# A change to a kernel

A Trainium2 kernel in Tile for eight cores. Each change is traced through the code before it is run; then its result is given, and at the end why.

## The inputs

From the reference program:

~~~python
kernel_name = 'mk_conv_preact_d1_conv_nhwc256_de0d3d'
~~~

The reference program's inputs, by name, type and shape, before any split over the cores:

~~~text
x: bfloat16 [4, 64, 64, 256]
L0_conv_coarse: bfloat16 [4, 32, 32, 256]
L0_conv_attend_w: bfloat16 [256, 256]
L0_conv_select_w: bfloat16 [256, 256]
L0_conv_offset_w: bfloat16 [512, 512]
L0_conv_om_w: bfloat16 [3, 3, 512, 216]
L0_conv_om_b: bfloat16 [216]
L0_conv_dcn_w: bfloat16 [3, 3, 256, 256]
L0_conv_dcn_b: bfloat16 [256]
~~~

## The kernel

This version passes the check below. Parts that the changes do not touch are left out, as marked.

~~~python
from contextlib import ExitStack
import ml_dtypes
import numpy as np
import concourse.bass as bass
import concourse.tile as tile
from concourse import mybir
from concourse.libnrt import (
    PhysicalAddress,
    get_dma_mask_from_physical,
    logical_to_physical_core_id,
)
BF = mybir.dt.bfloat16
F32 = mybir.dt.float32
U16 = mybir.dt.uint16
ALU = mybir.AluOpType
ACTF = mybir.ActivationFunctionType
PSUM = bass.MemoryType.PSUM
SP = mybir.EngineType.SP
POOL = mybir.EngineType.Pool
H = W = 64
C = 256
NG, NK = 8, 9
GK = NG * NK
HALF_ROWS = 32
TROWS, TCOLS = 50, 42
REACH = 8
WROWS = 24
WIN = WROWS * TCOLS
IDX_MAX = 22 * TCOLS + 40
FCOLS = 66
FMAX = 64 * FCOLS + 64
MAGIC = 12582912.0
NBLK = 8
OMS = 216 // 8
UPC = 6 * 64 + 6 * 32
def input_shard_spec():
    b = ("core_a", "core_b")
    return {
        "x": (b, None, None, None),
        "L0_conv_coarse": (b, None, None, None),
        "L0_conv_om_w": (None, None, None, ("core_a", "core_b", "hbm")),
    }
def _consts():
    bf = ml_dtypes.bfloat16
    p = np.arange(128)
    eye = np.eye(128, dtype=np.float32)
    perm = (p[:, None] == ((p % 8) * 16 + p // 8)[None, :]).astype(np.float32)
    mats = np.concatenate([eye, -TCOLS * perm, -perm, -eye], axis=1).astype(bf)
    hx = np.zeros((32, 64), np.float32)
    for u in range(64):
        i = u // 2
        o = i - 1 if u % 2 == 0 else i + 1
        hx[i, u] += 0.75
        hx[min(max(o, 0), 31), u] += 0.25
    def up_matrix(shift, lo, hi, first):
        m = np.zeros((4, 32, 6, 64), np.float32)
        n = np.zeros((4, 32, 6, 32), np.float32)
        for j in range(6):
# ... lines 59 to 61 left out
            i = u // 2
            o = i - 1 if u % 2 == 0 else i + 1
            if lo == 0:
                o = min(max(o, 0), 31)
            for row, wt in ((i, 0.75), (o, 0.25)):
                m[row - first, :, j, :] += wt * hx
# ... lines 68 to 74 left out
    ups[1, 1] = up_matrix(32 + 27, 0, 64, 28)
    ups = np.concatenate([np.stack([mid, mid])[:, None], ups], axis=1)
    ups = ups.transpose(0, 2, 1, 3).reshape(2, 128, 3 * UPC).astype(bf)
    tab = np.zeros((2, 128, 20), np.float32)
    for h in range(2):
# ... lines 80 to 86 left out
        for blk in range(8):
            rb, s = blk // 2, blk % 2
            start = 32 * h + 8 * rb + ky - REACH
            colbase = -1 if s == 0 else 23
            tab[h, :, 12 + blk] = IDX_MAX - ((63 - start) * TCOLS + 63 - colbase)
    grp = (p[:, None] // 8 == p[None, :] // 8).astype(np.float32) / (8.0 * H * W)
    kc = np.zeros((1, 216), np.float32)
    for ch in range(144):
        k = (ch // 2) % 9
        kc[0, ch] = (k // 3 - 1) if ch % 2 == 0 else (k % 3 - 1)
    hup = np.zeros((4, 32, 3, 2, 4, 32), np.float32)
    for kx in range(3):
# ... lines 99 to 113 left out
def kernel(tc, ins, outs):
    nc = tc.nc
    V, A, P, T, S = nc.vector, nc.scalar, nc.gpsimd, nc.tensor, nc.sync
# ... lines 117 to 128 left out
    recv = nc.dram_tensor("recv", [4, H, W, C], BF, kind="Internal")
    recv_far = nc.dram_tensor("recv_far", [4, H, W, C], BF, kind="Internal")
    iscr = [nc.dram_tensor(f"iscr{b}", [GK, 16, 32], U16, kind="Internal") for b in range(NBLK)]
    spid = S.partition_id()
    h = S.snap(spid % 2)
    with ExitStack() as top:
        const = top.enter_context(tc.tile_pool(name="const", bufs=1))
        wk = top.enter_context(tc.tile_pool(name="wk", bufs=1))
        wp3 = top.enter_context(tc.tile_pool(name="wp3", bufs=1))
        psp = top.enter_context(tc.tile_pool(name="psp", bufs=1, space=PSUM))
        mats = const.tile([128, 512], BF, name="mats")
        ident, mrow, mcol, nident = [mats[:, 128 * i : 128 * i + 128] for i in range(4)]
        tab = const.tile([128, 20], F32, name="tab")
        brow = const.tile([128, 216], BF, name="brow")
        ones = const.tile([128, 128], BF, name="ones")
        dcnb = const.tile([128, 2], BF, name="dcnb")
        sel = const.tile([128, 2, C], BF, name="sel")
        tabs = [
            const.tile([128, TROWS, TCOLS, 2], BF, name="tabL"),
            const.tile([128, TROWS, TCOLS, 2], BF, name="tabR"),
        ]
        Wf = const.tile([128, 2, 8, 2 * 9 * OMS], BF, name="Wf")
        Wd = const.tile([128, 9, 2, C], BF, name="Wd")
        xs = const.tile([128, 3, 2, 2, 34, 32], BF, name="xs")
        cv = const.tile([128, 2, 34, 32], BF, name="cv")
        zs = const.tile([128, 8, 8, 3, OMS], BF, name="zs")
        hup = const.tile([128, 3, 2, 128], BF, name="hup")
        fcx = const.tile([128, 16, C], BF, name="fcx")
        small = const.tile([128, 64], F32, name="small")
        bcast = const.tile([128, 4, 128], BF, name="bcast")
        reach = const.tile([128, 2 * NBLK], F32, name="reach")
        reachs = const.tile([128, 8, 1], F32, name="reachs")
        reach1 = const.tile([128, 1], F32, name="reach1")
        far = const.tile([128, 1], BF, name="far")
        farn = const.tile([128, 1], mybir.dt.int32, name="farn")
        def bank(name="ps"):
            return psp.tile([128, 512], F32, name=name, tag="ps", bufs=3)
        def dpbank():
            return psp.tile([128, 512], F32, name="z", tag="dp", bufs=2)
        def zhalf(q, half, z, eng=A):
            n = 0
            for c in range(2):
                for ky in range(3):
                    l = cv[:, c, 4 * q + ky : 4 * q + ky + 4, :].rearrange("p r c -> p (r c)")
                    w0 = (c * 9 + 3 * ky) * OMS
                    T.matmul(
                        z[:, 0 : 12 * OMS],
                        l,
                        Wf[:, 1, 4 * half : 4 * half + 4, w0 : w0 + 3 * OMS],
                        start=n == 0,
                        stop=n == 5,
                    )
                    n += 1
            (A.copy if eng is A else V.tensor_copy)(zs[:, q, 4 * half : 4 * half + 4].rearrange("p r k m -> p (r k m)"), z[:, 0 : 12 * OMS])
        def zquad(q):
            for half in range(2):
                zhalf(q, half, bank("z"))
        def conv_tile(b, t, om, mid=None):
            rb, s = b // 2, b % 2
            o = om[:, t, 0:216]
# ... lines 189 to 199 left out
        def new_om():
            return psp.tile([128, 2, 256], F32, name="om", tag="om", bufs=2)
        class Prep:
            def __init__(self, b, om, whole=None):
                self.b, self.om, self.whole = b, om, whole
            def farthest(self):
                for i in range(2):
                    past = wk.tile([128, 2, 144], BF, name="past")
                    A.activation(
                        past[:],
                        self.om[:, :, 0:144],
                        ACTF.Relu,
                        bias=small[:, 40:41],
                        scale=1.0 - 2 * i,
                        accum_out=reach[:, 2 * self.b + i : 2 * self.b + i + 1],
                    )
            def coords_u(self, t):
                b, om = self.b, self.om
                rb, s = b // 2, b % 2
                if t == 0:
                    self.u = wk.tile([128, 2, 2, GK], F32, name="u")
                uv = self.u[:].rearrange("p t y (k g) -> p t k g y", g=NG)
                q = om[:, t, 0:144].rearrange("p (g k y) -> p k g y", k=NK, y=2)
                A.activation(uv[:, t, :, :, 0], q[:, :, :, 0], ACTF.Relu, bias=tab[:, 2 * rb + t : 2 * rb + t + 1])
                A.activation(uv[:, t, :, :, 1], q[:, :, :, 1], ACTF.Relu, bias=tab[:, 8 + s : 9 + s])
            def coords_v(self):
                self.v = wk.tile([128, 2, 2, GK], F32, name="v")
                A.activation(self.v[:], self.u[:], ACTF.Relu, bias=small[:, 32:33], scale=-1.0)
                self.m = wk.tile([128, 2, GK], BF, name="m")
                A.activation(
                    self.m[:].rearrange("p t (k g) -> p t k g", g=NG),
                    self.om[:, :, 144:216].rearrange("p t (g k) -> p t k g", k=NK),
                    ACTF.Sigmoid,
                )
            def coords(self):
                self.coords_u(0)
                self.coords_u(1)
                self.coords_v()
            def round(self):
                r = self.r = wk.tile([128, 2, 2, GK], F32, name="r")
                V.tensor_scalar(r[:], self.v[:], -0.5, MAGIC, ALU.add, ALU.add)
                self.nn = wk.tile([128, 2, 2, GK], BF, name="nn")
                A.activation(self.nn[:], r[:], ACTF.Identity, bias=small[:, 33:34])
            def index(self):
                b, nn, row = self.b, self.nn, mrow
                origin, top = tab[0:GK, 12 + b : 13 + b], 35
                if self.whole is not None:
                    row, origin, top = self.whole, small[0:GK, 39:40], 37
                ip = bank("ip")
                for t in range(2):
# ... lines 250 to 252 left out
                sidx = wk.tile([GK, 16, 16], F32, name="sidx")
                A.activation(
                    sidx[:],
                    ip[0:GK, 0:256].rearrange("p (l h) -> p l h", h=16),
                    ACTF.Relu,
                    bias=origin,
                    scale=-1.0,
                )
                self.ixt = wk.tile([GK, 16, 2, 16], U16, name="ixt")
                for y in range(2):
                    A.activation(
                        self.ixt[:, :, y], sidx[:], ACTF.Relu, bias=small[0:GK, top + y : top + y + 1], scale=-1.0
                    )
            def index_store(self, q=S):
                q.dma_start(out=iscr[self.b][:], in_=self.ixt[:].rearrange("e l y i -> e l (y i)"))
            def index_direct(self, n):
                self.ix = wk.tile([128, NK, 32], U16, name="ix", bufs=2)
                for k in range(n):
                    S.dma_start(
                        out=self.ix[:, k, :], in_=self.ixt[NG * k : NG * k + NG].rearrange("g l y i -> g l (y i)")
                    )
            def index_load(self, lo=0):
                if lo == 0:
                    self.ix = wk.tile([128, NK, 32], U16, name="ix", bufs=2)
                S.dma_start(
                    out=self.ix[:, lo:], in_=iscr[self.b][NG * lo :].rearrange("(k g) l i -> (g l) k i", g=NG)
                )
            def frac(self):
                self.fr = wk.tile([128, 2, 2, GK], BF, name="fr")
                V.scalar_tensor_tensor(self.fr[:], self.r[:], -MAGIC, self.v[:], ALU.add, ALU.subtract)
            def wy0(self):
                self.wy = wk.tile([128, 2, 2, GK], BF, name="wy")
                V.tensor_tensor(self.wy[:, :, 0], self.m[:], self.fr[:, :, 0], ALU.mult)
            def wy1(self):
                V.tensor_tensor(self.wy[:, :, 1], self.m[:], self.wy[:, :, 0], ALU.add)
            def w40(self):
                self.w4 = wk.tile([128, 2, 2, 2, GK], BF, name="w4")
                fx = self.fr[:, :, 1].unsqueeze(2).broadcast_to([128, 2, 2, GK])
                V.tensor_tensor(self.w4[:, :, 0], self.wy[:], fx, ALU.mult)
            def w41(self):
                V.tensor_tensor(self.w4[:, :, 1], self.wy[:], self.w4[:, :, 0], ALU.add)
            def weights(self):
                self.frac()
                self.wy0()
                self.wy1()
                self.w40()
                self.w41()
            def weights_t(self, y):
                wp = bank("wp")
                for xx in range(2):
                    for t in range(2):
                        o = wp[0:GK].rearrange("p (n x) -> p n x", x=2)[:, 128 * t : 128 * t + 128, xx]
                        T.matmul(o, self.w4[:, t, xx, y], nident if xx != y else ident, start=True, stop=True)
                return wp
            def weights_c(self, y, wp, copy=A.copy):
                if y == 0:
                    self.wT = wk.tile([GK, 2, 512, 2], BF, name="wT", bufs=2)
                copy(self.wT[:, y], wp[0:GK].unsqueeze(2).broadcast_to([GK, 512, 2]))
            def weights_tc(self, copy=A.copy):
                self.weights_c(0, self.weights_t(0), copy)
                self.weights_c(1, self.weights_t(1))
        def load_x(b):
            for t in range(2):
                r = 8 * (b // 2) + 4 * t
                S.dma_start(
                    out=fcx[:, 2 * b + t, :],
                    in_=x[0, bass.ds(h * 32 + r, 4), 32 * (b % 2) : 32 * (b % 2) + 32, :],
                )
        preps = {}
        w3s = {}
        def new_w3(j):
            w3s[j] = wp3.tile([128, 3, 2048], BF, name="w3", bufs=3)
            return w3s[j]
        def load_w(j, taps=None):
            b, k3 = j // 3, j % 3
            if b >= NBLK:
                return
            w3 = w3s[j] if taps else new_w3(j)
            wT = preps[b].wT
            for kk in taps or range(2 if j in by_pe else 3):
                k = 3 * k3 + kk
                S.dma_start(
                    out=w3[:, kk],
                    in_=wT[NG * k : NG * k + NG]
                    .rearrange("g y n d -> g (y n d)")
                    .unsqueeze(1)
                    .broadcast_to([NG, 16, 2048]),
                )
        by_pe = (14, 15, 17, 18, 19, 20, 21, 22, 23)
        def expand(j, sel=None, kk=2, copy=A.copy):
            if sel is None and j not in by_pe:
                return
            for y in range(2):
                wp = bank("wx")
                l = bcast[0:GK, j % 3 if sel is None else sel, :]
                T.matmul(wp[:], l, preps[j // 3].wT[:, y, 0:512, 0], start=True, stop=True)
                (A.copy if y else copy)(
                    w3s[j][:, kk, 1024 * y : 1024 * y + 1024].rearrange("p (n d) -> p n d", d=2),
                    wp[:].unsqueeze(2).broadcast_to([128, 512, 2]),
                )
        with ExitStack() as st:
            sp = st.enter_context(tc.tile_pool(name="start", bufs=1))
            attw = sp.tile([128, 2, C], BF, name="attw")
            offx = sp.tile([128, 2, 512], BF, name="offx")
            offc = sp.tile([128, 2, 512], BF, name="offc")
            omw = sp.tile([128, 9, 4 * OMS], BF, name="omw")
            wmine = sp.tile([128, 2, 2 * 9 * OMS], BF, name="wmine")
            selT = sp.tile([128, 2, C], BF, name="selT")
            grp = sp.tile([128, 128], F32, name="grp")
            mfb = sp.tile([128, 2], BF, name="mfb")
            part = sp.tile([128, 4], F32, name="part")
            parts = sp.tile([128, 8, 4], F32, name="parts")
            picked = sp.tile([128, 4, 8], F32, name="picked")
            pair = sp.tile([128, 8], F32, name="pair")
            xo = sp.tile([128, 16, 258], BF, name="xo")
            xh = sp.tile([128, C], BF, name="xh")
            sp.tile([128, 2480], BF, name="pad")
            xT = sp.tile([128, 2, 34, W], BF, name="xT")
            dg = sp.tile([128, 2, 128], F32, name="dg")
            AT = sp.tile([128, 4, 512], BF, name="AT")
            sp.tile([128, 2304], BF, name="pad2")
            cg = sp.tile([128, 3, C], BF, name="cg")
            ups = sp.tile([128, 2, UPC], BF, name="ups")
            cgs = {g: cg[:, g, :] for g in range(3)}
            upm = {v: ups[:, v] for v in range(2)}
            manual = tc.manual_schedule(
                engines={mybir.EngineType.PE, mybir.EngineType.DVE, SP, mybir.EngineType.Activation, POOL}
            )
            st.enter_context(manual)
            V.memset(ones[:], 1.0)
            V.memset(brow[:], 0.0)
            V.memset(small[:, 32:33], 65.0)
            V.memset(small[:, 33:34], -MAGIC)
            V.memset(small[:, 40:41], 1.0 - REACH)
            V.memset(small[:, 22:24], -0.5)
            V.memset(small[:, 35:36], float(IDX_MAX))
            V.memset(small[:, 36:37], float(IDX_MAX + TCOLS))
            V.memset(xo[:, :, 0:1], 1.0)
            V.memset(xo[:, :, 257:258], 1.0)
            P.memset(xs[:, 0, :, 0, :, 0:1], 0.0)
            P.memset(xs[:, 2, :, 1, :, 31:32], 0.0)
            P.memset(tabs[0][:, :, 0, :], 0.0)
            P.memset(tabs[1][:, :, 41, :], 0.0)
            offw = ins["L0_conv_offset_w"]
            first_row = [(11, 0), (14, 0), (16, 1), (16, 4), (16, 7), (16, 10), (15, 13), (12, 16), (9, 19)]
            def load_coarse(g):
                mul, off = first_row[g]
                S.dma_start(
                    out=cgs[g],
                    in_=coarse[0, bass.ds(h * mul + off, 4), :, :].rearrange("r w c -> (r w) c"),
                )
            def load_ups(v):
                S.dma_start(
                    out=upm[v],
                    in_=ups_d[bass.ds(h, 1), :, v * UPC : v * UPC + UPC].rearrange("o p n -> (o p) n"),
                )
# ... lines 409 to 415 left out
            for j in range(2):
                S.dma_start(out=xo[:, 8 * j : 8 * j + 8, 1:257], in_=xown[:, 8 * j : 8 * j + 8, :])
            A.activation(small[:, 34:35], small[:, 32:33], ACTF.Sigmoid)
            load_coarse(1)
            load_ups(1)
# ... lines 421 to 436 left out
            for m in range(4):
                ps = bank()
                for f in range(2):
                    T.matmul(ps[:, 0:256], offx[:, f, m:512:4], selT[:, f, :], start=f == 0, stop=f == 1)
                (A.copy if m % 2 else V.tensor_copy)(AT[:, m, 0:256], ps[:, 0:256])
            with tc.collective(replica_groups=group, shared_outs=[Wf[:], parts[:]], sems=3) as wcc:
                for half in range(2):
                    if half == 1:
                        for m in range(4):
                            ps = bank()
# ... lines 447 to 450 left out
                            if m % 2:
                                A.mul(AT[:, m, 256:512], ps[:, 0:256], 2.0)
                            else:
                                V.tensor_scalar(AT[:, m, 256:512], ps[:, 0:256], 2.0, None, ALU.mult)
                    for c in range(2):
                        kt = 2 * half + c
                        ps = bank()
                        for m in range(4):
# ... lines 459 to 464 left out
                            )
                        (A.copy if c else V.tensor_copy)(
                            wmine[:, half, c * 9 * OMS : (c + 1) * 9 * OMS], ps[:, 0 : 9 * OMS]
                        )
                    wcc.remote_dma_broadcast_einops(
                        Wf[:, half], wmine[:, half], remote_sem=wcc.sems[half], repeat="R p f -> S p R f"
                    )
                def table_mm(g, tags=("ps", "ps")):
                    v = {1: 1, 6: 2}.get(g, 0)
                    nr = 6 if g < 8 else 2
                    msk = tab[:, 10:11] if g == 0 else tab[:, 11:12] if g >= 7 else None
                    res = []
                    for c in range(2):
                        ps = psp.tile([128, 512], F32, name="ps", tag=tags[c], bufs={"ps": 3, "dp": 2, "f": 1}[tags[c]])
                        T.matmul(ps[:, 0 : nr * 64], cgs[g][:, c:C:2], upm[v][:, 0 : nr * 64], start=True, stop=True)
                        res.append((6 * g, nr, c, ps[:, 0 : nr * 64].rearrange("p (r w) -> p r w", w=W), msk))
                    return res
                def columns(s, res, eng):
                    for r0, nr, c, psv, msk in res:
                        o = tabs[s][:, r0 : r0 + nr, 1 - s : 42 - s, c]
                        i = psv[:, :, 23 * s : 23 * s + 41]
                        if msk is not None:
                            (eng.mul if eng is A else eng.tensor_scalar_mul)(o, i, msk)
                        else:
                            (eng.copy if eng is A else eng.tensor_copy)(o, i)
                def table(g, eng):
                    res = table_mm(g)
                    columns(0, res, A)
                    columns(1, res, eng)
                def vertical(g, ps=None):
                    v = {1: 1, 6: 2}.get(g, 0)
                    r0 = 6 * g - 8
                    lo = max(-r0, 0)
                    ps = ps or bank()
                    for c in range(2):
                        T.matmul(ps[:, 192 * c : 192 * c + 192], cgs[g][:, c:C:2], upm[v][:, 384:UPC], start=True, stop=True)
                    A.copy(
                        cv[:, :, r0 + lo : r0 + 6, :],
                        ps[:, 0:384].rearrange("p (t r w) -> p t r w", t=2, w=32)[:, :, lo:6, :],
                    )
                gram = [psp.tile([128, 512], F32, name=f"gram{c}", tag="dp", bufs=2) for c in range(2)]
                def stats(t, i, first, last):
                    T.matmul(gram[0][:, 0:129], t[:, i, 1:129], t[:, i, 0:129], start=first, stop=last)
                    T.matmul(gram[1][:, 0:129], t[:, i, 129:257], t[:, i, 129:258], start=first, stop=last)
# ... lines 509 to 515 left out
                for i2 in range(8):
# ... lines 517 to 528 left out
                    for c in range(2):
                        (A.copy if c else V.tensor_copy)(
                            xT[:, c, 4 * i2 + 1 : 4 * i2 + 5, :],
                            ps[:, c * 256 : c * 256 + 256].rearrange("p (r w) -> p r w", w=W),
# ... lines 533 to 537 left out
                for c in range(2):
                    V.tensor_reduce(part[:, 2 + c : 3 + c], dg[:, c], axis=mybir.AxisListType.X, op=ALU.add)
                wcc.remote_dma_broadcast_einops(parts[:], part[:], remote_sem=wcc.sems[2], repeat="R p f -> S p R f")
                vertical(1)
                vertical(2)
                dg2 = sp.tile([128, 2, 128], F32, name="dg")
# ... lines 544 to 552 left out
            S.dma_start(out=bcast[:], in_=bc_d[:, :, :])
            for half in (1, 0):
                wcc.wait_inc(wcc.sems[half], 16, acquire=[Wf[:, half]])
            wcc.wait_inc(wcc.sems[2], 16, acquire=[parts[:]])
            table(0, V)
# ... lines 558 to 567 left out
            )
            V.tensor_reduce(small[:, 0:4], picked[:], axis=mybir.AxisListType.X, op=ALU.add)
            pst = psp.tile([128, 2, C], F32, name="pst", tag="f", bufs=1).rearrange("p t c -> p (t c)")
            T.matmul(pst[:, 0:4], grp[:], small[:, 0:4], start=True, stop=True)
            mg, ex2 = small[:, 4:6], small[:, 6:8]
            zhalf(0, 1, zb[1])
            zhalf(1, 0, zb[2])
            V.tensor_copy(small[:, 4:8], pst[:, 0:4])
            var, rstd, mf, sg = small[:, 8:10], small[:, 10:12], small[:, 12:14], small[:, 14:16]
            sc, nb = small[:, 16:18], small[:, 18:20]
            V.tensor_tensor(var, mg, mg, ALU.mult)
            V.tensor_tensor(var, ex2, var, ALU.subtract)
            V.tensor_scalar(var, var, 1e-5, None, ALU.add)
            P.tensor_tensor(rstd, var, small[:, 22:24], ALU.pow)
            V.scalar_tensor_tensor(mf, small[:, 0:2], 1.0 / (H * W), mg, ALU.mult, ALU.subtract)
            V.tensor_tensor(mfb[:], mf, rstd, ALU.mult)
            for o in range(2):
                for c in range(2):
                    T.matmul(pst[:, 4 + o : 5 + o], attw[:, c, o * 128 : o * 128 + 128], mfb[:, c : c + 1], start=c == 0, stop=c == 1)
            A.activation(sg, pst[:, 4:6], ACTF.Sigmoid)
            zhalf(1, 1, zb[3])
            om0, om1 = new_om(), new_om()
            p0, p1 = preps[0], preps[1] = Prep(0, om0), Prep(1, om1)
            V.scalar_tensor_tensor(sc, sg, 1.0, rstd, ALU.add, ALU.mult)
            V.scalar_tensor_tensor(nb, mg, -1.0, sc, ALU.mult, ALU.mult)
            def normalized(s, c, lo, hi, eng):
                for kx in (1, 0, 2):
                    a = 32 * s + kx - 1
                    a0, a1 = max(a, 0), min(a + 32, 64)
                    o = xs[:, kx, c, s, lo:hi, a0 - a : a1 - a]
                    i = xT[:, c, lo:hi, a0:a1]
                    if eng is A:
                        A.activation(o, i, ACTF.Identity, bias=nb[:, c : c + 1], scale=sc[:, c : c + 1])
                    else:
                        eng.tensor_scalar(o, i, sc[:, c : c + 1], nb[:, c : c + 1], ALU.mult, ALU.add)
                if lo == 0 or hi == 34:
                    row, msk = (0, 10) if lo == 0 else (33, 11)
                    hv = xs[:, :, c, s, row, :]
                    if eng is A:
                        A.mul(hv, hv, tab[:, msk : msk + 1])
                    else:
                        eng.tensor_scalar(hv, hv, tab[:, msk : msk + 1], None, ALU.mult)
            normalized(0, 0, 0, 6, V)
            normalized(0, 1, 0, 6, A)
# ... lines 612 to 622 left out
            t2 = table_mm(2)
            t3 = table_mm(3, ("dp", "dp"))
            columns(1, t2, V)
            p0.coords()
# ... lines 627 to 634 left out
            p0.weights_tc(V.tensor_copy)
            new_w3(0)
            load_w(0, (1, 2))
            expand(0, 3, 0, V.tensor_copy)
            p0.index_load(3)
            load_w(1)
            for g in (3, 4):
                vertical(g, dpbank())
# ... lines 643 to 645 left out
            conv_tile(1, 1, om1)
            V.tensor_copy(small[:, 24:26], dcnb[:])
            p1.coords()
            columns(1, t4, A)
            load_w(2)
        with ExitStack() as st:
            gp = st.enter_context(tc.tile_pool(name="gp", bufs=1, reuse_waits="tile"))
            depth = 3
            def gather(b, k3, whole=None):
                rb, s = b // 2, b % 2
                g3 = gp.tile([128, 3, 2048], BF, name="g3", bufs=depth)
                for kk in range(3):
                    k = 3 * k3 + kk
                    if whole is None:
                        r0 = (8 * rb + k // 3) * TCOLS
                        words = tabs[s][:].rearrange("p r c e -> p (r c e)").bitcast(F32)[:, r0 : r0 + WIN]
                    else:
                        words = whole[:].rearrange("p r c e -> p (r c e)").bitcast(F32)
                    P.indirect_copy(
                        g3[:, kk].bitcast(F32).rearrange("p (n e) -> p n e", e=2),
                        words.rearrange("p (n e) -> p n e", e=2),
                        preps[b].ix[:, k, :],
                        True,
                    )
                return g3
            def blend(g3, w3, mode, then=(), tapwise=False, pool=False):
                then = dict(then)
                s3 = gp.tile([128, 3, 1024], BF, name="s3", bufs=depth)
                def rows(lo, hi, o, eng=V):
                    eng.tensor_tensor(o[:, lo:hi, 0:1024], g3[:, lo:hi, 0:1024], g3[:, lo:hi, 1024:2048], ALU.add)
                for kk in range(3):
                    V.tensor_tensor(g3[:, kk], g3[:, kk], w3[:, kk], ALU.mult)
                    if tapwise:
                        rows(kk, kk + 1, s3)
                    if kk in then:
                        then[kk]()
                if not tapwise:
                    if pool:
                        rows(2, 3, s3, P)
                    rows(0, 2 if mode == 3 or pool else 3, g3 if mode == 2 else s3)
                if 3 in then:
                    then[3]()
                if mode == 2:
                    gv = g3[:, :, 0:1024].rearrange("p k (n x e) -> p k n x e", x=2, e=2)
                    o = s3[:, :, 0:512].rearrange("p k (n e) -> p k n e", e=2)
                    V.tensor_tensor(o, gv[:, :, :, 0], gv[:, :, :, 1], ALU.add)
                n = {1: 2, 2: 1, 3: 2}[mode]
                src = [(s3[:, kk], n) for kk in range(3)]
                if mode == 3:
                    src[2] = (g3[:, 2], 4)
                return src
            def dcn(dp, src, k3):
                for kk in range(3):
                    tap(dp, src[kk], 3 * k3 + kk)
            def tap(dp, src, k, ts=(0, 1)):
                if isinstance(dp, list):
                    for t in ts:
                        pixels(dp[t], src, k, 128 * t, 128 * t + 128)
                else:
                    pixels(dp, src, k, 0, 256)
            def pixels(dp, src, k, lo, hi):
                s, n = src
                px = s[:, 0 : 512 * n].rearrange("p (y n x e) -> p y n x e", y=max(n // 2, 1), n=256, e=2)
                for e in range(2):
                    for half in range(2):
                        for i in range(n):
                            T.matmul(
                                dp[:, half, 0 : hi - lo],
                                Wd[:, k, e, half * 128 : half * 128 + 128],
                                px[:, i // 2, lo:hi, i % 2, e],
                                start=(k + e + half + i == 0),
                                stop=(k == 8 and e == 1 and half == 1 and i == n - 1),
                            )
            def relu(dp, n=C, split=0):
                rr = [wk.tile([128, C], BF, name=f"rr{half}", bufs=2) for half in range(2)]
                for half in range(2):
                    bias = small[:, 24 + half : 25 + half]
                    if split:
                        V.tensor_scalar(rr[half][:, 0:n], dp[:, half, 0:n], bias, 0.0, ALU.add, ALU.max)
                    else:
                        A.activation(rr[half][:, 0:n], dp[:, half, 0:n], ACTF.Relu, bias=bias)
                return rr
            def base(b, f, ts=(0, 1)):
                rb, s = b // 2, b % 2
                for i, t in enumerate(ts):
                    r = 8 * rb + 4 * t + 1
                    for c in range(2):
                        l = xs[:, 1, c, s, r : r + 4, :].rearrange("p r c -> p (r c)")
                        T.matmul(f[:, i], l, sel[:, c, :], start=i + c == 0, stop=False)
                    T.matmul(f[:, i], ident, fcx[:, 2 * b + t, :], start=False, stop=False)
                return f
            def finish(b, f, rr, ts=(0, 1)):
                n = len(ts)
                for i in range(n):
                    for half in range(2):
                        T.matmul(
                            f[:, i, half * 128 : half * 128 + 128],
                            rr[half][:, 128 * i : 128 * i + 128],
                            ident,
                            start=False,
                            stop=i + half == n,
                        )
                A.copy(fcx[:, 2 * b + ts[0] : 2 * b + ts[0] + n], f[:, 0:n])
            def rect(dram, bi, h0, b, ts):
                r, s = 32 * h0 + 8 * (b // 2) + 4 * ts[0], b % 2
                return dram[bi, r : r + 4 * len(ts), 32 * s : 32 * s + 32, :].rearrange(
                    "(t r) w c -> r w t c", t=len(ts)
                )
            def rows_of(dram, b, ts):
                r, s = 8 * (b // 2) + 4 * ts[0], b % 2
                return dram[:].rearrange("b (h r) w c -> (b h) r w c", h=2)[
                    1:8, r : r + 4 * len(ts), 32 * s : 32 * s + 32, :
                ]
            def copy_out(blocks):
                for arm in tc.SwitchCoreId([POOL], n=128):
                    if arm.logical % 8 == 0:
                        for b in blocks:
                            P.dma_start(out=rows_of(out, b, (0, 1)), in_=rows_of(recv, b, (0, 1)))
            def send(cc, j, blocks, late=(), recv=recv, ts=(0, 1)):
                for arm in tc.SwitchCoreId([POOL], n=128):
                    me = arm.logical % 8
                    root = arm.logical - me
                    if me == 0:
                        if j == 0:
                            cc.wait_entry_barrier(synchronizes=[recv[:]])
                        total = sum(
                            bin(get_dma_mask_from_physical(logical_to_physical_core_id(root + q), arm.pa.phys)).count("1")
                            for q in range(1, 8)
                        )
                        if blocks:
                            cc.wait_inc(cc.sems[j], total * len(blocks), acquire=[rows_of(recv, b, ts) for b in blocks])
                        for b in late:
                            P.dma_start(out=rows_of(out, b, ts), in_=rows_of(recv, b, ts))
                        continue
                    phys = logical_to_physical_core_id(root)
                    pa = PhysicalAddress.from_phys(phys)
                    mask = get_dma_mask_from_physical(arm.pa.phys, phys)
                    for b in blocks:
                        cc.remote_dma(
                            rect(recv, me // 2, me % 2, b, ts),
                            fcx[:, 2 * b + ts[0] : 2 * b + ts[-1] + 1, :],
                            remote_sem=cc.sems[j],
                            pid=pa.pnc,
                            routing_id=pa.rid,
                            dma_engine_mask=mask,
                        )
                for b in blocks:
                    for t in ts:
                        r = 8 * (b // 2) + 4 * t
                        S.dma_start(out=out[0, r : r + 4, 32 * (b % 2) : 32 * (b % 2) + 32, :], in_=fcx[:, 2 * b + t, :])
# ... lines 796 to 798 left out
            with tc.collective(replica_groups=group, shared_outs=[recv[:], reachs[:]], sems=10) as cc:
                with tc.manual_schedule(engines=engines):
                    last = None
                    load_x(0)
                    nsent = 0
                    ahead = {}
                    def gathered(b, k3):
                        for j in range(3 * b + k3, min(3 * b + k3 + 3, 3 * NBLK)):
                            if j not in ahead:
                                ahead[j] = gather(j // 3, j % 3)
                        return ahead[3 * b + k3]
                    for b in range(NBLK):
                        dp = psp.tile([128, 2, C], F32, name="dp", tag="dp", bufs=2)
                        if b == NBLK - 1:
                            dp = [dp, psp.tile([128, 2, C], F32, name="dp", tag="dp", bufs=2)]
                        nxt = None
                        prv = preps.get(b + 1)
                        mode = {0: (1, 2, 1), 1: (1, 2, 2), 2: (1, 2, 2), 3: (1, 2, 1), 6: (1, 3, 1)}.get(b, (1, 1, 1))
                        g3 = gathered(b, 0)
                        if b == 0:
                            prv = None
                            s3 = blend(g3, w3s[0], 1, {1: p1.round, 2: p1.weights}, True)
                            om = new_om()
# ... lines 822 to 830 left out
                        def mid():
                            if last:
                                finish(*last)
                            if prv:
                                wps.append(prv.weights_t(0))
                            if b == 0:
                                p1.weights_tc()
                        if b + 2 < NBLK:
                            conv_tile(b + 2, 1, om, mid)
                            nxt = preps[b + 2] = Prep(b + 2, om)
                            nxt.coords()
                        else:
                            mid()
                        if prv:
# ... lines 845 to 850 left out
                        if b == 0:
                            rest = gp.tile([128, 3, 1024], BF, name="s3", bufs=3).rearrange("p a b -> p (a b)")
# ... lines 853 to 855 left out
                            for n, v in enumerate((0, 2)):
                                upm[v] = rest[:, 1024 + n * UPC : 1024 + n * UPC + UPC]
                                load_ups(v)
                        dcn(dp, s3, 0)
                        if b == NBLK - 1:
                            expand(3 * b + 2)
                            fs = [psp.tile([128, 2, C], F32, name="f", tag="f", bufs=1), new_om()]
# ... lines 863 to 869 left out
                        g3 = gathered(b, 1)
                        s3 = blend(g3, w3s[3 * b + 1], mode[1], {3: nxt.round} if nxt and b else {}, b == NBLK - 1)
                        if b == 0:
                            nxt.round()
                        if prv:
                            prv.weights_c(1, wps[1])
                        load_w(3 * b + 3)
                        if b + 4 < 8:
                            zquad(b + 4)
                        if b == 0:
                            dcn(dp, s3, 1)
                        if nxt:
                            nxt.index()
                            nxt.index_store()
                        load_w(3 * b + 4)
                        if nxt:
                            nxt.index_load()
                        if b:
                            dcn(dp, s3, 1)
                        if b == 0:
                            p1.farthest()
                        if nxt:
                            nxt.farthest()
                        if b < 3:
                            table(5 + b, A)
                        if b < 2:
                            vertical(5 + b)
                        if b == 2:
                            table(8, A)
                        expand(3 * b + 3)
                        if b + 3 < NBLK:
                            om = new_om()
                            conv_tile(b + 3, 0, om)
                        if b < NBLK - 1:
                            f = base(b, psp.tile([128, 2, C], F32, name="f", tag="f", bufs=1))
                        g3 = gathered(b, 2)
                        if b == 6:
                            V.tensor_reduce(reach1[:], reach[:], axis=mybir.AxisListType.X, op=ALU.max)
                            cc.remote_dma_broadcast_einops(
                                reachs[:], reach1[:], remote_sem=cc.sems[9], repeat="R p f -> S p R f"
                            )
                        if b == NBLK - 1:
                            break
                        prep = {0: nxt.frac, 1: nxt.wy0, 2: nxt.wy1, 3: nxt.w40} if nxt else {}
                        s3 = blend(g3, w3s[3 * b + 2], mode[2], prep)
                        load_w(3 * b + 5)
                        dcn(dp, s3, 2)
                        last = (b, f, relu(dp))
                        expand(3 * b + 4)
                        if b < NBLK - 2:
                            expand(3 * b + 5)
                    w3 = w3s[23]
                    s3 = gp.tile([128, 3, 1024], BF, name="s3", bufs=depth)
                    for kk in range(2):
                        V.tensor_tensor(g3[:, kk], g3[:, kk], w3[:, kk], ALU.mult)
                        V.tensor_tensor(s3[:, kk], g3[:, kk, 0:1024], g3[:, kk, 1024:2048], ALU.add)
                        tap(dp, (s3[:, kk], 2), 6 + kk)
                    for t in range(2):
                        gv = g3[:, 2].rearrange("p (y n) -> p y n", y=2)[:, :, 512 * t : 512 * t + 512]
                        wv = w3[:, 2].rearrange("p (y n) -> p y n", y=2)[:, :, 512 * t : 512 * t + 512]
                        V.tensor_tensor(gv, gv, wv, ALU.mult)
                        V.tensor_tensor(s3[:, 2, 512 * t : 512 * t + 512], gv[:, 0], gv[:, 1], ALU.add)
                    for t in range(2):
                        tap(dp, (s3[:, 2], 2), 8, (t,))
                    for t in range(2):
                        finish(b, fs[t], relu(dp[t], 128, t), (t,))
                        send(cc, nsent + t, [b], [b], ts=(t,))
                    cc.wait_inc(cc.sems[9], 16, acquire=[reachs[:]])
                    V.tensor_reduce(reach1[:], reachs[:].rearrange("p r o -> p (r o)"), axis=mybir.AxisListType.X, op=ALU.max)
                    V.tensor_scalar(far[:], reach1[:], 0.0, None, ALU.is_gt)
                    ps = bank()
                    T.matmul(ps[:, 0:1], ones[:], far[:], start=True, stop=True)
                    A.copy(farn[:], ps[:, 0:1])
        with ExitStack() as st:
            gp = st.enter_context(tc.tile_pool(name="far", bufs=1))
            depth = 1
            anyfar = nc.values_load(farn[0:1, 0:1], min_val=0, max_val=128)
            with tc.If(anyfar > 0):
                rowf = gp.tile([128, 128], BF, name="rowf")
                tabw = gp.tile([128, FCOLS, FCOLS, 2], BF, name="tabw")
                cgw = gp.tile([128, 12, C], BF, name="cgw")
                upw = gp.tile([128, 3, 384], BF, name="upw")
                V.tensor_scalar(rowf[:], mrow, FCOLS / TCOLS, None, ALU.mult)
                V.memset(small[:, 39:40], 0.0)
                V.memset(small[:, 37:38], float(FMAX))
                V.memset(small[:, 38:39], float(FMAX + FCOLS))
                V.memset(tabw[:, :, 0:66:65, :], 0.0)
                for v, hh in ((0, 0), (1, 0), (2, 1)):
                    S.dma_start(out=upw[:, v], in_=ups_d[hh, :, v * UPC : v * UPC + 384])
                firsts = [0] + list(range(1, 29, 3)) + [28]
                for g, f0 in enumerate(firsts):
                    S.dma_start(out=cgw[:, g], in_=coarse[0, f0 : f0 + 4, :, :].rearrange("r w c -> (r w) c"))
                    v = {0: 1, 11: 2}.get(g, 0)
                    j0, j1, r0 = {0: (2, 6, 0), 11: (4, 6, 64)}.get(g, (0, 6, 2 * f0 + 2))
                    for c in range(2):
                        ps = bank()
                        T.matmul(ps[:, 0:384], cgw[:, g, c:C:2], upw[:, v], start=True, stop=True)
                        V.tensor_copy(
                            tabw[:, r0 : r0 + j1 - j0, 1:65, c],
                            ps[:, 64 * j0 : 64 * j1].rearrange("p (r w) -> p r w", w=W),
                        )
                for b in range(NBLK):
                    om = new_om()
                    conv_tile(b, 0, om)
                    conv_tile(b, 1, om)
                    p = preps[b] = Prep(b, om, rowf[:])
                    p.coords()
                    p.round()
                    p.index()
                    p.index_store()
                    p.index_load()
                    p.weights()
                    p.weights_tc()
                    load_x(b)
                    f = base(b, psp.tile([128, 2, C], F32, name="f", tag="f", bufs=1))
                    dp = psp.tile([128, 2, C], F32, name="dp", tag="dp", bufs=2)
                    for k3 in range(3):
                        load_w(3 * b + k3)
                        dcn(dp, blend(gather(b, k3, tabw), w3s[3 * b + k3], 1), k3)
                    finish(b, f, relu(dp))
                with tc.collective(replica_groups=group, shared_outs=[recv_far[:]], sems=1) as cc:
                    send(cc, 0, list(range(NBLK)), list(range(NBLK)), recv_far)
~~~

## The check

Each version is built for the chip and then run in the instruction-level simulator with its race detector on. The run must end, and the outputs must be finite and agree with the reference within bounds. A version can fail by a data race, a semaphore race, a deadlock, NaN or inf, wrong values, a read of memory that it has not written, or a refusal by the build. The simulator fills memory that was never written with NaN and refuses most reads of bytes that still belong to an earlier tile. Tile gives a tile its slot at its first write; tiles of one tag take their slots in the order in which the code first writes them, while other ready work may be reordered; a deadlock over slots is found when the kernel is built.

## Change 1, to the kernel above

~~~diff
--- before.py
+++ after.py
@@ -338,7 +338,7 @@
                     .unsqueeze(1)
                     .broadcast_to([NG, 16, 2048]),
                 )
-        by_pe = (14, 15, 17, 18, 19, 20, 21, 22, 23)
+        by_pe = (14, 15, 17, 18, 20, 21, 22, 23)
         def expand(j, sel=None, kk=2, copy=A.copy):
             if sel is None and j not in by_pe:
                 return
@@ -718,12 +718,10 @@
                             )
             def relu(dp, n=C, split=0):
                 rr = [wk.tile([128, C], BF, name=f"rr{half}", bufs=2) for half in range(2)]
-                for half in range(2):
-                    bias = small[:, 24 + half : 25 + half]
-                    if split:
-                        V.tensor_scalar(rr[half][:, 0:n], dp[:, half, 0:n], bias, 0.0, ALU.add, ALU.max)
-                    else:
-                        A.activation(rr[half][:, 0:n], dp[:, half, 0:n], ACTF.Relu, bias=bias)
+                if split:
+                    V.tensor_scalar(rr[1][:, 0:n], dp[:, 1, 0:n], small[:, 25:26], 0.0, ALU.add, ALU.max)
+                for half in range(2 - split):
+                    A.activation(rr[half][:, 0:n], dp[:, half, 0:n], ACTF.Relu, bias=small[:, 24 + half : 25 + half])
                 return rr
             def base(b, f, ts=(0, 1)):
                 rb, s = b // 2, b % 2
@@ -984,7 +982,8 @@
                     f = base(b, psp.tile([128, 2, C], F32, name="f", tag="f", bufs=1))
                     dp = psp.tile([128, 2, C], F32, name="dp", tag="dp", bufs=2)
                     for k3 in range(3):
-                        load_w(3 * b + k3)
+                        new_w3(3 * b + k3)
+                        load_w(3 * b + k3, range(3))
                         dcn(dp, blend(gather(b, k3, tabw), w3s[3 * b + k3], 1), k3)
                     finish(b, f, relu(dp))
                 with tc.collective(replica_groups=group, shared_outs=[recv_far[:]], sems=1) as cc:
~~~

### Trace

1. Hunks in diff order.
 - `by_pe` loses 19. This touches `load_w(19)` and `expand(19)`: the `w3` tile of j=19 (tag w3, bufs=3), `preps[6].wT`, and two PSUM tiles of tag "ps".
 - `relu`: with `split` = 1, half 1 goes to V and half 0 now goes to A. With `split` = 0, both halves stay on A. This touches the `rr0`/`rr1` tiles (bufs=2), the `dp` bank and `small[:, 24:26]`.
 - Far path: `load_w(j)` becomes `new_w3(j)` plus `load_w(j, range(3))`. This touches `w3` tap 2 in the `tc.If` block.

2. Who fills tap 2 of w3[19]? Before, `range(2 if j in by_pe else 3)` gave kk 0 and 1, and `expand(19)` wrote `w3s[j][:, 2]`. Now 19 is not in the tuple, so kk = 0, 1, 2 go by DMA, and `expand(19)` returns at `if sel is None and j not in by_pe: return`. Both sites test the same tuple, so no tap is lost or written twice.

3. Are the bytes the same? j=19 gives b=6, k3=1, and for kk=2, k=5. The DMA source is `wT[40:48]`, viewed as 8 x 2048, repeated 16 times: 128 rows of 2048 bf16. The destination `w3[:, 2]` is 128 x 2048. 40+8 = 48 lies within GK = 72. The free length is 2*512*2 = 2048, in y, n, d order. `expand` wrote y at offset 1024*y with n, d inside, which is the same order. `weights_c` fills all of `wT[:, y]` for both y, with the value doubled along d. The layout agrees.

4. Is wT of block 6 written before the DMA is issued? At b=5, `prv` is preps[6]. `prv.weights_c(1, wps[1])` precedes `load_w(3 * b + 3)` = load_w(18), and `load_w(3 * b + 4)` = load_w(19) follows. The y=0 half is placed in or near left-out lines 845 to 850. Taps 0 and 1 of the same call already read both y of that tile, so tap 2 sits behind the same producers. Tile draws the dependency and puts a wait on it.

5. Can the added DMA deadlock on the slot? The three `w3` slots mean j=19 takes the space of j=16. The readers of w3[16] are the multiplies in `blend(g3, w3s[3 * b + 1], ...)` at b=5, coded before load_w(19). SP therefore waits on V work whose own `w3` input was issued earlier on SP. Taps 0 and 1 already wait on this slot; tap 2 adds a transfer behind them and nothing that V's blend(16) needs. The next item, `nxt.index_load()` for block 7, is delayed a little but not blocked. The consumer, the tap-2 multiply of blend 19 at b=6, waits for the third DMA instead of A's copy. No cycle.

6. Does removing two "ps" tiles upset the PSUM ring? `expand(19)` stood at the end of b=5, between `relu(dp)` and `expand(20)`. Each of its banks was written by one matmul and freed by one copy on A. Its removal takes acquisitions away. The tiles held longer are `wps[0]` and `wps[1]`, with at most three banks in the tag. The tiles next in line on PE are those of expand(20), itself short-lived. In earlier trips, such as b=2 (j=10 and j=11), both expand calls return and the ring still proceeds. No holder now waits for a tile that expand(19) used to free.

7. Is `wT` reused too early? It has bufs=2: block 6's slot would next be needed by an eighth block, which in the main loop does not exist. The far path's new wT waits for its readers, the new DMA included.

8. The relu change, by hand. The main-loop call is `relu(dp)`, split = 0: `range(2)`, A with bias columns 24 and 25, as before. The last block's t=0 is `relu(dp[0], 128, 0)`: the same on A with n=128. For t=1, split = 1: V writes `rr[1][:, 0:128]` from `dp[:, 1, 0:128]` with `small[:, 25:26]`; then `range(1)` gives half 0 on A with `small[:, 24:25]`. Each half is written exactly once, and `finish` reads `rr[half][:, 0:128]` only, since n = 1. No unwritten column is read.

9. Operands: V takes a PSUM fp32 tensor, an fp32 pointer scalar and an immediate, writing bf16 to SBUF. A takes PSUM in with a pointer bias. `V.tensor_copy(small[:, 24:26], dcnb[:])` wrote both columns long before. max(x+b, 0) and Relu(x+b) are the same function.

10. Do V and A now collide in one bank? dp[1] is 2*256*4 = 2048 bytes, one bank, with half 0 and half 1 in disjoint columns across all quadrants. The Trainium skill's PSUM page counts read against read between ScalarE and VectorE as a collision, even at disjoint columns. Both go through the same tile `dp[1]`, and Tile orders any same-bank pair of two engines within a tensor. A's read of half 0 thus waits for V's read of half 1. dp[0] is a separate tile, hence another bank. The collision closes on that tracking.

11. Does this new order form a ring? PE: tap 8 for t=0, tap 8 for t=1, finish 0, finish 1. V: multiplies and adds for both t, then relu half 1. A: two relus for t=0, the copy of fs[0] after finish 0, then relu half 0 for t=1 after V. V's relu needs only the taps of dp[1], which PE issues before finish 0. Finish 1 waits for A and V, neither of which needs finish 1 first. Acyclic.

12. The rr slots: the last three makers are b=6, then t=0, then t=1. The third pair needs the b=6 pair released by `finish(*last)`, run in `mid()` early in b=7. That is behind everything here. rr1's first write moves ahead of rr0's, but they are different tags.

13. Far path: `range(3)` is truthy, so `w3 = w3s[j] if taps else new_w3(j)` takes the tile just made, and `for kk in taps or ...` loads 0, 1, 2. j runs 0 to 23 and b at most 7, so there is no early return. Previously by_pe indices left tap 2 unfilled here, as no expand is called; now all three taps are written before `blend` multiplies them. One tile per j, first written by its DMA, with 3 slots released by the blend's multiplies in code order: no slot cycle. No new space is taken.

14. Weighing: no fault was found in any hunk. The riskiest new access is A's read of half 0 of dp[1] beside V's read of half 1 in the same bank; it closes on both reading one tile, `dp[t]`, whose bank accesses Tile serializes. Second is the DMA of tap 5 for block 6, closed by `prv.weights_c(1, wps[1])` preceding it. The forecast is a pass.

Verdict before the run: it passes the check (chance of passing: 92 in 100).

### Result

The version passed the check.

## Why change 1 passed

A near version read memory that it had not written, or went out of bounds:

~~~text
concourse.bass_interp.WorkerFailure: Worker process crashed during simulation: 1 (exit code 1), 2 (exit code 1), 3 (exit code 1), 4 (exit code 1), 5 (exit code 1), 6 (exit code 1), 7 (exit code 1), 8 (exit code 1)
Worker 1 raised RuntimeError: Attempt to read data for sbuf tensor w3_5092 (id: 365) accessed memory that's potentially conflicting with
- w3_4870 (line 324, id: 342)
(The other workers' errors are in this exception's `raised`, and on stderr.)
~~~

From that version to this one:

~~~diff
--- before.py
+++ after.py
@@ -339,5 +339,5 @@
                     .broadcast_to([NG, 16, 2048]),
                 )
-        by_pe = (14, 15, 17, 18, 19, 20, 21, 22, 23)
+        by_pe = (14, 15, 17, 18, 20, 21, 22, 23)
         def expand(j, sel=None, kk=2, copy=A.copy):
             if sel is None and j not in by_pe:
@@ -719,10 +719,8 @@
             def relu(dp, n=C, split=0):
                 rr = [wk.tile([128, C], BF, name=f"rr{half}", bufs=2) for half in range(2)]
-                for half in range(2):
-                    bias = small[:, 24 + half : 25 + half]
-                    if split:
-                        V.tensor_scalar(rr[half][:, 0:n], dp[:, half, 0:n], bias, 0.0, ALU.add, ALU.max)
-                    else:
-                        A.activation(rr[half][:, 0:n], dp[:, half, 0:n], ACTF.Relu, bias=bias)
+                if split:
+                    V.tensor_scalar(rr[1][:, 0:n], dp[:, 1, 0:n], small[:, 25:26], 0.0, ALU.add, ALU.max)
+                for half in range(2 - split):
+                    A.activation(rr[half][:, 0:n], dp[:, half, 0:n], ACTF.Relu, bias=small[:, 24 + half : 25 + half])
                 return rr
             def base(b, f, ts=(0, 1)):
@@ -937,5 +935,5 @@
                     cc.wait_inc(cc.sems[9], 16, acquire=[reachs[:]])
                     V.tensor_reduce(reach1[:], reachs[:].rearrange("p r o -> p (r o)"), axis=mybir.AxisListType.X, op=ALU.max)
-                    V.tensor_scalar(far[:], reach1[:], 0.0, None, ALU.is_ge)
+                    V.tensor_scalar(far[:], reach1[:], 0.0, None, ALU.is_gt)
                     ps = bank()
                     T.matmul(ps[:, 0:1], ones[:], far[:], start=True, stop=True)
@@ -985,5 +983,6 @@
                     dp = psp.tile([128, 2, C], F32, name="dp", tag="dp", bufs=2)
                     for k3 in range(3):
-                        load_w(3 * b + k3)
+                        new_w3(3 * b + k3)
+                        load_w(3 * b + k3, range(3))
                         dcn(dp, blend(gather(b, k3, tabw), w3s[3 * b + k3], 1), k3)
                     finish(b, f, relu(dp))
~~~

The place where it could most easily have broken is tap 2 of `w3` in the far path. `load_w` without taps loads `range(2 if j in by_pe else 3)`, so for a j in `by_pe` it leaves kk=2 to `expand`, and the far loop never calls `expand`. `blend` still multiplies `g3[:, kk]` by `w3[:, kk]` for kk 0 to 2. In this version `new_w3(3 * b + k3)` followed by `load_w(3 * b + k3, range(3))` writes all three taps by DMA before that multiply.

The near version kept `load_w(3 * b + k3)` there and tested `ALU.is_ge` against 0.0. `reach` is a sum of Relu values, so it is never negative; `is_ge` is always true and the `tc.If(anyfar > 0)` branch always runs. A `w3` tile was then read while bytes of it still belonged to an earlier `w3` tile, as the message says: `w3_5092` against `w3_4870`. The message does not name j; likely it is 14, the first in `by_pe`.

Here `is_gt` enters the branch only if some reach is above zero. The kernel at the top has the same hole, differs from the near version only in `is_gt`, and passed, so these inputs do not enter the branch. The pass therefore does not execute the new load; that the load is right follows from the code. The deciding rule, that most reads of bytes still belonging to an earlier tile are refused, comes from the check, and that this one is refused from the message.

On a chip. No chip run of this version is shown, and a pass in the simulator leaves that open.

The trace in hindsight. The forecast was right. Step 13 meets the near version's fault: it names the unfilled tap 2 for `by_pe` indices and the line that fills it. It does not ask whether the far branch runs, which is what let the old kernel pass with that hole; these inputs do not enter it, as the near version shows by failing with `is_ge` alone changed.

Step 12 is right for the main loop only: "the last three makers are b=6, then t=0, then t=1. The third pair needs the b=6 pair released". With bufs=2, that holds for the third pair, but in the far path `finish(b, f, relu(dp))` makes more pairs, so these are the last three only of the main loop.

Step 7 miscounts in "an eighth block, which in the main loop does not exist": the eighth block is block 7, which exists and takes block 5's slot. Block 6's slot would next go to block 8, a ninth, so the conclusion stands.

Step 4 leans partly on left-out lines for the y=0 half. The pass settles steps 5, 6 and 11 for the build; step 10's bank order rests on Tile's tracking.

To carry over. When a tuple decides which of two writers fills part of a tile, check that every caller of the first writer either also calls the second or has the first fill that part, including callers inside a runtime branch that the test inputs may skip.
